# Expert slot counting in the routing stage: bf16 one-hots fed straight to the position matmuls, running totals on GpSimd and, for the drain trips, on VectorE

A Trainium2 kernel in raw Bass, reviewed for correctness before it was run.

## The reference

~~~python
import numpy as np
import jax
import jax.numpy as jnp
def _softmax(x, axis=-1):
    return jax.nn.softmax(x, axis=axis)
def _gelu(x):
    return jax.nn.gelu(x, approximate=True)
def _silu(x):
    return jax.nn.silu(x)
def _sigmoid(x):
    return jax.nn.sigmoid(x)
def _layernorm(x, axis=-1, eps=1e-05):
    m = jnp.mean(x, axis=axis, keepdims=True)
    v = jnp.var(x, axis=axis, keepdims=True)
    return (x - m) / jnp.sqrt(v + eps)
def _scatter_add(tgt, idx, src, axis=0):
    return tgt.at[idx].add(src)
def _segment_sum(src, seg, n):
    return jax.ops.segment_sum(src, seg, n)
kernel_name = 'mk_seq_preln_d1_jaxref_r8_7ce3b1'
def setup_inputs(seed: int=0):
    np.random.seed(seed)
    _w = jnp.asarray
    def _L0_attn_setup():
        import jax, jax.numpy as jnp
        import numpy as np
        B, T, D, H = (4, 256, 128, 16)
        HEAD_DIM = D // H
        LOCAL_WINDOW = 64
        def _rotate_half(t):
            t1, t2 = jnp.split(t, 2, axis=-1)
            return jnp.concatenate([-t2, t1], axis=-1)
        def _apply_rope(q, k):
            Tq, d = (q.shape[2], q.shape[3])
            half = d // 2
            theta = 1.0 / 10000.0 ** (jnp.arange(half, dtype=jnp.float32) / half)
            pos = jnp.arange(Tq, dtype=jnp.float32)
            freqs = pos[:, None] * theta[None, :]
            freqs = jnp.concatenate([freqs, freqs], axis=-1)
            cos = jnp.cos(freqs)[None, None]
            sin = jnp.sin(freqs)[None, None]
            q = q * cos + _rotate_half(q) * sin
            k = k * cos + _rotate_half(k) * sin
            return (q, k)
        key = jax.random.key(seed)
        k1, k2, k3 = jax.random.split(key, 3)
        x = jax.random.normal(k1, (B, T, D), dtype=jnp.float32)
        Wqkv = jax.random.normal(k2, (D, 3 * D), dtype=jnp.float32) * 0.02
        Wout = jax.random.normal(k3, (D, D), dtype=jnp.float32) * 0.02
        return {'x': x, 'Wqkv': Wqkv, 'Wout': Wout}
    _L0_attn_in = _L0_attn_setup()
    def _L0_ffn_setup():
        import jax, jax.numpy as jnp
        import numpy as np
        B, S, D = (2, 256, 128)
        E, G, K = (32, 8, 4)
        H, SH = (256, 256)
        CAP_FACTOR = 1.25
        def _l2norm(v):
            n = jnp.linalg.norm(v, axis=-1, keepdims=True)
            return v / jnp.maximum(n, 1e-12)
        key = jax.random.key(seed)
        ks = jax.random.split(key, 10)
        x = jax.random.normal(ks[0], (B, S, D), jnp.float32)
        group_centroids = jax.random.normal(ks[1], (G, D), jnp.float32) * 0.02
        expert_centroids = jax.random.normal(ks[2], (E, D), jnp.float32) * 0.02
        bias = jnp.zeros((E,), jnp.float32)
        sd_in = 1.0 / np.sqrt(D).astype(np.float32)
        sd_h = 1.0 / np.sqrt(H).astype(np.float32)
        wg = jax.random.normal(ks[3], (E, D, H), jnp.float32) * sd_in
        wu = jax.random.normal(ks[4], (E, D, H), jnp.float32) * sd_in
        wd = jax.random.normal(ks[5], (E, H, D), jnp.float32) * sd_h
        sg = jax.random.normal(ks[6], (D, SH), jnp.float32) * sd_in
        su = jax.random.normal(ks[7], (D, SH), jnp.float32) * sd_in
        sd_w = jax.random.normal(ks[8], (SH, D), jnp.float32) * sd_h
        return dict(x=x, group_centroids=group_centroids, expert_centroids=expert_centroids, bias=bias, wg=wg, wu=wu, wd=wd, sg=sg, su=su, sd=sd_w)
    _L0_ffn_in = _L0_ffn_setup()
    _d = {'L0_attn_x': _L0_attn_in['x'], 'L0_attn_Wqkv': _L0_attn_in['Wqkv'], 'L0_attn_Wout': _L0_attn_in['Wout'], 'L0_ffn_group_centroids': _L0_ffn_in['group_centroids'], 'L0_ffn_expert_centroids': _L0_ffn_in['expert_centroids'], 'L0_ffn_bias': _L0_ffn_in['bias'], 'L0_ffn_wg': _L0_ffn_in['wg'], 'L0_ffn_wu': _L0_ffn_in['wu'], 'L0_ffn_wd': _L0_ffn_in['wd'], 'L0_ffn_sg': _L0_ffn_in['sg'], 'L0_ffn_su': _L0_ffn_in['su'], 'L0_ffn_sd': _L0_ffn_in['sd']}
    _x0 = _d['L0_attn_x']
    _d['L0_attn_x'] = jax.random.normal(jax.random.fold_in(jax.random.key(seed), 1), (4, 1024, 128), dtype=_x0.dtype)
    del _x0
    return _d
def reference(L0_attn_x, L0_attn_Wqkv, L0_attn_Wout, L0_ffn_group_centroids, L0_ffn_expert_centroids, L0_ffn_bias, L0_ffn_wg, L0_ffn_wu, L0_ffn_wd, L0_ffn_sg, L0_ffn_su, L0_ffn_sd):
    def _L0_attn_ref(x, Wqkv, Wout):
        import jax, jax.numpy as jnp
        import numpy as np
        B, T, D, H = (4, 256, 128, 16)
        HEAD_DIM = D // H
        LOCAL_WINDOW = 64
        def _rotate_half(t):
            t1, t2 = jnp.split(t, 2, axis=-1)
            return jnp.concatenate([-t2, t1], axis=-1)
        def _apply_rope(q, k):
            Tq, d = (q.shape[2], q.shape[3])
            half = d // 2
            theta = 1.0 / 10000.0 ** (jnp.arange(half, dtype=jnp.float32) / half)
            pos = jnp.arange(Tq, dtype=jnp.float32)
            freqs = pos[:, None] * theta[None, :]
            freqs = jnp.concatenate([freqs, freqs], axis=-1)
            cos = jnp.cos(freqs)[None, None]
            sin = jnp.sin(freqs)[None, None]
            q = q * cos + _rotate_half(q) * sin
            k = k * cos + _rotate_half(k) * sin
            return (q, k)
        Bx, Tx, C = x.shape
        h, d, w = (H, HEAD_DIM, LOCAL_WINDOW)
        qkv = x @ Wqkv
        q, k, v = jnp.split(qkv, 3, axis=-1)
        q = q.reshape(Bx, Tx, h, d).transpose(0, 2, 1, 3)
        k = k.reshape(Bx, Tx, h, d).transpose(0, 2, 1, 3)
        v = v.reshape(Bx, Tx, h, d).transpose(0, 2, 1, 3)
        q, k = _apply_rope(q, k)
        idx = jnp.arange(Tx)
        dist = idx[None, :] - idx[:, None]
        allowed = (dist <= 0) & (dist >= -(w - 1))
        scores = jnp.einsum('bhqd,bhkd->bhqk', q, k) / jnp.sqrt(jnp.float32(d))
        scores = jnp.where(allowed[None, None], scores, -jnp.inf)
        weights = jax.nn.softmax(scores, axis=-1)
        out = jnp.einsum('bhqk,bhkd->bhqd', weights, v)
        out = out.transpose(0, 2, 1, 3).reshape(Bx, Tx, C)
        return out @ Wout
    def _L0_ffn_ref(x, group_centroids, expert_centroids, bias, wg, wu, wd, sg, su, sd):
        import jax, jax.numpy as jnp
        import numpy as np
        B, S, D = (2, 256, 128)
        E, G, K = (32, 8, 4)
        H, SH = (256, 256)
        CAP_FACTOR = 1.25
        def _l2norm(v):
            n = jnp.linalg.norm(v, axis=-1, keepdims=True)
            return v / jnp.maximum(n, 1e-12)
        b, s, d = x.shape
        xf = x.reshape(-1, d)
        N = xf.shape[0]
        shared = jax.nn.silu(xf @ sg) * (xf @ su) @ sd
        xn = _l2norm(xf)
        group_scores = xn @ _l2norm(group_centroids).T
        n_top_groups = max(1, G // 2)
        _, top_group_idx = jax.lax.top_k(group_scores, n_top_groups)
        expert_scores = xn @ _l2norm(expert_centroids).T + bias
        expert_to_group = jnp.arange(E) // (E // G)
        sel = jnp.zeros((N, G), xf.dtype).at[jnp.arange(N)[:, None], top_group_idx].set(1.0)
        group_mask = sel[:, expert_to_group]
        masked = expert_scores * group_mask + (1.0 - group_mask) * -1000000000.0
        top_scores, top_idx = jax.lax.top_k(masked, K)
        gates = jax.nn.softmax(top_scores, axis=-1)
        capacity = max(1, int(N / E * K * CAP_FACTOR))
        flat_e = top_idx.reshape(-1)
        flat_g = gates.reshape(-1)
        tok = jnp.repeat(jnp.arange(N), K)
        onehot = jax.nn.one_hot(flat_e, E, dtype=jnp.int32)
        pos = jnp.cumsum(onehot, axis=0)[jnp.arange(N * K), flat_e] - 1
        keep = pos < capacity
        e_s = jnp.where(keep, flat_e, E)
        p_s = jnp.where(keep, pos, 0)
        buf = jnp.zeros((E + 1, capacity, d), xf.dtype).at[e_s, p_s].set(xf[tok])[:E]
        h = jax.nn.silu(jnp.einsum('ecd,edh->ech', buf, wg)) * jnp.einsum('ecd,edh->ech', buf, wu)
        out_e = jnp.einsum('ech,ehd->ecd', h, wd)
        gathered = out_e[flat_e, jnp.minimum(pos, capacity - 1)]
        contrib = gathered * (flat_g * keep.astype(xf.dtype))[:, None]
        routed = jnp.zeros_like(xf).at[tok].add(contrib)
        return (shared + routed).reshape(b, s, d)
    x = L0_attn_x
    x = x + _L0_attn_ref(_layernorm(x, axis=-1), L0_attn_Wqkv, L0_attn_Wout)
    x = x + _L0_ffn_ref(_layernorm(x, axis=-1), L0_ffn_group_centroids, L0_ffn_expert_centroids, L0_ffn_bias, L0_ffn_wg, L0_ffn_wu, L0_ffn_wd, L0_ffn_sg, L0_ffn_su, L0_ffn_sd)
    return x
_drawn_inputs = setup_inputs
def setup_inputs(seed=0):
    import zlib
    import numpy as np
    out = dict(_drawn_inputs(seed))
    spreads = {'L0_ffn_bias': (0.0, 0.1)}
    factors = {}
    for name, (base, spread) in spreads.items():
        noise = np.random.default_rng([zlib.crc32(name.encode()), seed]).standard_normal(out[name].shape)
        drawn = base * np.exp(spread * noise) if base else spread * noise
        out[name] = jnp.asarray(drawn.astype(out[name].dtype))
    for name, factor in factors.items():
        out[name] = (out[name] * factor).astype(out[name].dtype)
    return out
~~~

## The kernel before

This version passed the check below.

Parts that the change does not touch are left out, as marked.

~~~python
from collections import namedtuple
from contextlib import ExitStack
import concourse.bass as bass
from concourse import mybir
F32 = mybir.dt.float32
F32R = mybir.dt.float32r
BF16 = mybir.dt.bfloat16
U32 = mybir.dt.uint32
ALU = mybir.AluOpType
ACT = mybir.ActivationFunctionType
AX = mybir.AxisListType
P = 128
H, DH, WIN = 16, 8, 64
HALF = DH // 2
STRIP = 64
NS = P // STRIP
NG = H // NS
NPART = 6
Q_SLOTS = ((0, 1, 3), (3, 1, 2), (5, 1, 1))
K_SLOTS = ((1, 2, 3), (0, 4, 2), (2, 1, 1))
PEN_ROW = NPART * DH
PW = 2 * P
NX = 4
NU = PW // P * H // 4
NEG = -1e30
NE, NGR, TOPG, TOPK = 32, 8, 4, 4
EPG = NE // NGR
FF = 256
EPS = 1e-5
# ... lines 30 to 32 left out
def constants(N, T):
# ... lines 34 to 40 left out
    kb = np.arange(P)[None, :]
    head_rows = np.zeros((P, NG), np.float32)
    for s in range(NS):
        for part in range(2):
            head_rows[STRIP * s + part * NG:STRIP * s + (part + 1) * NG] = np.eye(NG)
    fields = {
# ... lines 47 to 50 left out
        "head_rows": head_rows,
        "zero": np.zeros((P, 1)),
        "pen": np.where(p % STRIP == PEN_ROW, NEG, 0.0)[:, None],
        "numbers": np.tile(np.arange(NE), (P, 1)),
        "first": np.tile(np.arange(NE) * (cap // P), (P, 1)),
        "limit": np.tile((np.arange(NE) + 1) * cap, (P, 1)),
# ... lines 57 to 64 left out
    return np.concatenate([np.asarray(a, np.float32) for a in fields.values()], 1), where, cap
def block_kernel(nc, x, w_qkv, w_out, group_c, expert_c, bias, w_g, w_u, w_d, s_g, s_u, s_d, const, out, where, cap):
    BT, T, D = x.shape
    N = BT * T
    NT = N // P
    NP = N // PW
    NSLOT = NE * cap
    ST = cap // P
    ROW = D + 2
    OOB = float(1 << 20)
    QK_SCALE = float(DH) ** -0.5
    CH = cap // 2
    TAB = where["cos"][0]
    NM = N // 512
    DRAIN = 3
    EARLY = 6
    NR = 16
    CSTEPS = 2
    SUMS = NT // 2
    PE_SUMS = tuple(range(2, SUMS, 3))
    DVE_SUMS = tuple(q for q in range(SUMS) if q not in PE_SUMS)
    GROUPS = ((0, 2), (2, 4), (4, 12), (12, 20), (20, 28), (28, 32))
    def group_of(n):
        return [g for g, (first, last) in enumerate(GROUPS) if first <= 2 * n < last][0]
    NB = 3
    NZERO = 32
    FILL_ROWS = (0, 64, P)
    NFILL = 16
    FIRST_FILLS = 0
    assert FILL_ROWS[1] * ST >= PW
    assert D == P and cap % P == 0 and NT % 2 == 0 and H * DH == D and T % PW == 0 and T // PW == NX
    x_v = x.rearrange("b (t p) d -> p (b t) d", p=P)
    out_v = out.rearrange("b (t p) d -> p (b t) d", p=P)
    slots_d = nc.dram_tensor("expert_slots", [NSLOT, ROW], F32, kind="Internal").ap()
    pairs_d = nc.dram_tensor("pair_results", [N * TOPK, D], F32, kind="Internal").ap()
    q_d = nc.dram_tensor("rotated_queries", [NP, NPART, DH, NS, NG * PW], BF16, kind="Internal").ap()
    k_d = nc.dram_tensor("rotated_keys", [NP, NPART, DH, NS, NG * (WIN + PW)], BF16, kind="Internal").ap()
    slots_v = slots_d.rearrange("(e p j) c -> e p (j c)", p=P, j=ST)
    pairs_v = pairs_d.rearrange("(p t k) d -> t p (k d)", p=P, k=TOPK)
    with ExitStack() as ctx:
        def sb(name, shape, dt=F32, stack=None):
            return (stack or ctx).enter_context(nc.sbuf_tensor(name, shape, dt))
        def sem(name):
            return ctx.enter_context(nc.semaphore(name))
        bank_pairs = [ctx.enter_context(nc.psum_tensor(f"banks{i}", [P, 2, 512], F32)) for i in range(4)]
# ... lines 110 to 113 left out
        cst = sb("cst", [P, TAB])
        def field(name):
            at, n = where[name]
            return cst[:, at:at + n]
        ident = field("ident")
        numbers = field("numbers")
        pair = field("pair")
        wqkv = sb("wqkv", [P, 3 * D])
        wp = sb("wp", [P, 2, D])
# ... lines 123 to 159 left out
        rec = sb("rec", [P, 2, H])
        on = sb("on", [P, 2, D])
        oT = sb("oT", [P, PW])
        xfe = sb("xfe", [P, NB, 2, TOPK, ROW])
        sc = sb("sc", [P, 2, NGR + NE])
        es = sb("es", [P, 2, NE])
        es2 = sb("es2", [P, 2, NE])
        gm8 = sb("gm8", [P, 2, 8])
        gi8 = sb("gi8", [P, 2, 8], U32)
        geq = sb("geq", [P, 2, NGR, TOPG])
        gsel = sb("gsel", [P, 2, NGR])
        gpen = sb("gpen", [P, 2, NGR])
        em8 = sb("em8", [P, 2, 8])
        ei8 = sb("ei8", [P, 2, 8], U32)
        ed4 = sb("ed4", [P, 2, TOPK])
        ex4 = sb("ex4", [P, 2, TOPK])
        exs = sb("exs", [P, 2])
        exr = sb("exr", [P, 2])
        oh = sb("oh", [P, 2, TOPK, NE])
        sum2 = sb("sum2", [P, NE])
        marks = sb("marks", [P, 2, 3, NE], BF16)
        over = sb("over", [P, 2, NE])
        place = sb("place", [P, 2, NE])
        ohp = sb("ohp", [P, 2, TOPK, NE])
        sidx = sb("sidx", [P, NB, 2, TOPK], U32)
        sgw = sb("sgw", [P, FF])
        suw = sb("suw", [P, FF])
        sdw = sb("sdw", [P, 2, D])
        wgu = sb("wgu", [P, 2, 2, FF])
        wdn = sb("wdn", [P, 2, 2, D])
        zero = sb("zero", [P, TOPK * D])
        xg = sb("xg", [P, 2, ST, ROW])
        ypair = sb("ypair", [P, 2, ST, 2])
        yidx = sb("yidx", [P, 2, ST], U32)
        with ExitStack() as attention_only:
            qS = sb("qS", [P, NX, NG, PW], BF16, attention_only)
            kS = sb("kS", [P, NX, NG, WIN + PW], BF16, attention_only)
            pt = sb("pt", [P, NU, 512], F32, attention_only)
            vals = sb("vals", [P, 2, 2, 2, H, 32], F32, attention_only)
# ... lines 199 to 209 left out
        p2_scores exp_done pv_done pv_evac pvT_done recip onorm oT_done oT_evac wout_done x1_ready ln2 powers_set w_pow off2_ready unit_ready xf_ready xf_copied
        xfT_done xfT_evac router_done sc_ready route gate_exp gate_done marks_added sel_ready acc_ready pos_done
        pos_read slots slot_ready sh_gu sh_act sh_mul sh_down sh_added
        xgT_done xgT_hi xgT_lo wgu_hi wgu_lo gu_done h_act h_mul down_done y_evac ypair_ready yidx_ready half_sum comb_step sum_done sum_out stored""".split()
        S = namedtuple("Semaphores", names)(*[sem(n) for n in names])
# ... lines 215 to 230 left out
        def lagged_steps(eng, step, count, ahead):
            FIRST = 3
            LAST = FIRST + (count - 1 - FIRST) // 2 * 2
# ... lines 234 to 245 left out
        def _(sp):
# ... lines 247 to 260 left out
            def zero_pairs(i):
                per = NT // NZERO
                sp.dma_start(pairs_d.rearrange("(p t k) d -> p t (k d)", p=P, k=TOPK)[:, i * per:(i + 1) * per],
                             zero[:, :].unsqueeze(1).broadcast_to([P, per, TOPK * D])).then_inc(S.zeroed, 16)
            def fill_slots(piece):
                part, i = piece // NFILL, piece % NFILL
# ... lines 267 to 269 left out
                sp.dma_start(rows, xg[0:(hi - lo) // 2, :, :, :].rearrange("p r j c -> p (r j c)").unsqueeze(1)
                             .broadcast_to([(hi - lo) // 2, per, 2 * ST * ROW])).then_inc(filled[part], 16)
            def write_part(m, a):
                for w, (to, (first, step, count), lead) in enumerate(((q_d, Q_SLOTS[a], WIN), (k_d, K_SLOTS[a], 0))):
# ... lines 274 to 276 left out
                    sp.dma_start(rows, parts[:, m % 2, a, w, lead:].unsqueeze(1)
                                 .broadcast_to([P, count, WIN + PW - lead])).then_inc(S.qk_written, 16)
            sp.wait_ge(S.fill_done, 3)
            for piece in range(FIRST_FILLS):
# ... lines 281 to 362 left out
        def _(pool):
# ... lines 364 to 372 left out
            def first_power(group):
                first, last = GROUPS[group]
                pool.wait_ge(S.ve1_ready, group + 1)
                pool.wait_ge(S.cent_len, 1)
                g.tensor_tensor(pn[:, first:last], ve1[:, first:last], mhalf[:, 0:last - first], ALU.pow).then_inc(S.n_pow, 1)
            first_power(0)
            first_power(1)
# ... lines 380 to 384 left out
            def step(n, f, p, s, w, r, z):
                y = z - 1 if z is not None and 0 < z and z - 1 + 4 < NP else None
                def dispatch(m, j, k):
                    g.indirect_dma_start(
                        out=slots_d, out_offset=bass.IndirectOffsetOnAxis(ap=sidx[:, m % NB, j, k:k + 1], axis=0),
                        in_=xfe[:, m % NB, j, k, :], in_offset=None, bounds_check=NSLOT - 1,
                        oob_is_err=False).then_inc(dispatched[m % NB], 16)
                def paced(maxima_done):
                    if p is not None:
                        pool.wait_ge(S.p1_reduced, NU * p + maxima_done)
                        hold(pool)
                if f is not None and f < 3:
                    first_power(f + 2)
                if f == 0:
                    g.memset(zero[:, :], 0.0).then_inc(S.zero_done, 1)
                    g.memset(xT_all[:, 0:WIN], 0.0).then_inc(S.fills, 1)
                    g.memset(mp[:, :, :, :], 0.0).then_inc(S.fills, 1)
                    g.memset(vals[:, :, :, :, :, :].rearrange("p x j b h c -> p (x j b h c)"), 0.0).then_inc(S.vals_zero, 1)
                    pool.wait_ge(S.vals_zero, 1)
                    g.memset(vals[:, :, :, :, :, DH:DH + 1], 1.0).then_inc(S.fills, 1)
                if f == 2:
                    first_power(5)
                def counted():
                    pool.wait_ge(S.sel_ready, r + 1)
                    if r == 0:
                        pool.wait_ge(S.casts, 6)
                    wait(pool, S.acc_ready, r)
                    m = marks[:, r % 2]
                    g.tensor_tensor(sum2[:, :], m[:, 1], m[:, 2], ALU.add).then_inc(S.marks_added, 1)
                    pool.wait_ge(S.marks_added, r + 1)
                    wait(pool, S.pos_done, r)
                    g.tensor_tensor(marks[:, 1 - r % 2, 0], m[:, 0], sum2[:, :], ALU.add).then_inc(S.acc_ready, 1)
                def ready(m):
                    if m < len(FILL_ROWS) - 1:
                        pool.wait_ge(filled[m], 16 * NFILL)
                    pool.wait_ge(S.xf_copied, m + 1)
                    pool.wait_ge(S.xf_ready, 2 * m + 2)
                    pool.wait_ge(S.gate_done, 2 * m + 2)
                    pool.wait_ge(S.slot_ready, m + 1)
                    hold(pool)
                def behind(signal, value):
                    pool.wait_ge(signal, value)
                    hold(pool)
                def lengths_raised():
                    pool.wait_ge(S.ln2, 6 * w + 6)
                    if w == 0:
                        pool.wait_ge(S.powers_set, 3)
                    wait(pool, S.xf_ready, 2 * (w - 1))
                    wait(pool, S.unit_ready, w - 1)
                    g.tensor_tensor(pout[:, w % 2], pin[:, :, :], powers[:, :, :], ALU.pow).then_inc(S.w_pow, 1)
                if p is None and z is not None:
# ... lines 436 to 444 left out
                        behind(S.exp_done, NU * s + 4)
                    elif w is not None:
                        behind(S.oT_evac, w + 1)
                    dispatch(z, 0, 1)
                    if w is not None:
                        behind(S.x1_ready, w + 1)
                    dispatch(z, 0, 2)
                    if w is not None:
                        lengths_raised()
                    elif r is not None:
                        behind(S.sc_ready, r + 1)
                    dispatch(z, 0, 3)
                    if s is not None:
                        behind(S.exp_done, NU * s + 6)
                    dispatch(z, 1, 0)
                    if s is not None:
                        behind(S.exp_done, NU * s + 8)
                    dispatch(z, 1, 1)
                    if r is not None:
                        counted()
                    for k in range(2, TOPK):
                        dispatch(z, 1, k)
                    return
                if y is not None:
                    behind(S.slot_ready, z + 1)
                    dispatch(y, 1, 0)
                    paced(4)
                    dispatch(y, 1, 1)
                    if f is not None:
                        behind(S.rope_sum, f + 1)
                    elif s is not None:
                        behind(S.exp_done, NU * s + 4)
                    dispatch(y, 1, 2)
                    paced(6)
                    dispatch(y, 1, 3)
                if z is not None:
                    ready(z)
                    if w is not None:
                        behind(S.x1_ready, w + 1)
                    dispatch(z, 0, 0)
                    if f is not None:
                        behind(S.split_mid, f + 1)
                    else:
                        behind(S.exp_done, NU * s + 6)
                    dispatch(z, 0, 1)
# ... lines 490 to 493 left out
                if r is not None:
                    counted()
                if z is not None:
                    dispatch(z, 0, 3)
            attention_steps(step)
            pool.wait_ge(S.zeroed, 16 * NZERO)
            def scatter(e, c, more):
                pool.wait_ge(S.yidx_ready, e + 1)
                for j in range(ST):
                    if j == 3 and more:
                        pool.wait_ge(S.h_mul, 4 * e + 8)
                    pool.wait_ge(S.y_evac, ST * e + (j + 1))
                    hold(pool)
                    g.indirect_dma_start(
                        out=pairs_d, out_offset=bass.IndirectOffsetOnAxis(ap=yidx[:, c, j:j + 1], axis=0),
                        in_=yout[:, c, j, :], in_offset=None, bounds_check=N * TOPK - 1,
                        oob_is_err=False).then_inc(y_sent[c], 16)
            with pool.Fori(0, NE // 2 - 1) as i:
                for c in range(2):
# ... lines 513 to 516 left out
        def _(act):
# ... lines 518 to 529 left out
            def step(n, f, p, s, w, r, z):
# ... lines 531 to 572 left out
                if z is not None:
                    act.wait_ge(S.route, 16 * z + 15)
                    wait(act, S.gate_done, 2 * z)
                    for j in range(2):
# ... lines 577 to 588 left out
                if f is not None:
# ... lines 590 to 594 left out
                    else:
                        if f == 0:
                            act.wait_ge(S.const_loaded, 16)
                        a.copy(lead, field("zero").unsqueeze(2).broadcast_to([P, 3, WIN])).then_inc(S.key_lead, 1)
                    if f == 0:
                        act.wait_ge(S.cent_len, 3)
# ... lines 601 to 610 left out
                if f == 0:
                    act.wait_ge(S.strip_fill, 2)
                    a.copy(kS[:, 0, :, 0:WIN], field("pen").unsqueeze(2).broadcast_to([P, NG, WIN])).then_inc(S.strip_pen, 1)
                if r is not None:
                    a.copy(xfe[:, r % NB, :, :, D:D + 1],
# ... lines 616 to 641 left out
                if f == 1:
                    a.copy(pick[:, :, :], field("head_rows").unsqueeze(2).broadcast_to([P, NG, P])).then_inc(S.pick_cast, 1)
                exponentials(1, 1)
                if p is not None:
# ... lines 646 to 689 left out
        def _(pe):
# ... lines 691 to 693 left out
            def shared_gate_up(m, halves=(0, 1)):
# ... lines 695 to 699 left out
                for h in halves:
                    cols = slice(h * P, (h + 1) * P)
                    wait(pe, S.sh_act, 2 * m + (h - 1) if m else 0)
                    mm(bank[h][:, :], sgw[:, cols], xfT_all[:, m * 512:(m + 1) * 512], start=True, stop=True).then_inc(S.sh_gu, 1)
                    wait(pe, S.sh_mul, 2 * m + (h - 1) if m else 0)
                    mm(bank[2 + h][:, :], suw[:, cols], xfT_all[:, m * 512:(m + 1) * 512], start=True, stop=True)\
                      .then_inc(S.sh_gu, 1)
# ... lines 707 to 718 left out
            def step(n, f, p, s, w, r, z):
# ... lines 720 to 832 left out
                def routed():
                    pe.wait_ge(S.xfT_evac, r + 1)
                    for j in range(2):
                        at = PW + j * (NGR + NE)
                        last = mm(bank[5][:, at:at + NGR + NE], xfT_all[:, r * PW + j * P:r * PW + (j + 1) * P],
                                  centT[:, :], start=True, stop=True)
                    last.then_inc(S.router_done, 1)
                if f is not None and s is None:
                    norm_turned()
                    projection_swapped()
                    projection()
                if p is not None:
                    first_scores(0, 0)
                if w is not None:
                    weighted_values(w, 1, 1)
                if f is not None and s is not None:
                    norm_turned()
                if s is not None:
                    second_scores(0, 0)
                if w is not None:
                    pe.wait_ge(S.pv_evac, 2 * w + 2)
                    pe.wait_ge(S.mT_evac, min(w + 2, NP))
                    wait(pe, S.x1_ready, w)
                    for j in range(2):
                        for q in range(4):
                            last = nc.tensor.transpose(bank[6 + j][:, q * P:(q + 1) * P], pvT[:, j, q * P:(q + 1) * P],
                                                       ident)
                        last.then_inc(S.pvT_done, 1)
                if z is not None:
                    pe.wait_ge(S.sel_ready, z + 1)
                    wait(pe, S.acc_ready, z)
                    pe.wait_ge(S.v_evac, 3 * min(z + 4, NP))
                    both = bank[4][:, 0:2 * NE].rearrange("p (j e) -> p j e", j=2)
                    m = marks[:, z % 2]
                    mm(both, before_b[:, :], m[:, 1:3], start=True, stop=False, skip_group_check=True)
                    mm(both, ones_b[:, :], m[:, 0:1].broadcast_to([P, 2, NE]), start=False, stop=False,
                       skip_group_check=True)
                    mm(both[:, 1], ones_b[:, :], m[:, 1], start=False, stop=True, skip_group_check=True)\
                      .then_inc(S.pos_done, 1)
                if w == NP - 1:
                    tokens_turned()
                    shared_gate_up(0, (0,))
                    routed()
                if r == NP - 1:
                    shared_down(0)
                    shared_gate_up(1, (1,))
                if f is not None and s is not None:
                    projection_swapped()
                if p is not None:
                    first_scores(0, 1)
                if f is not None and s is not None:
                    projection()
                if s is not None:
                    second_scores(0, 1)
                if w is not None:
                    pe.wait_ge(S.onorm, w + 1)
                    for j in range(2):
# ... lines 890 to 900 left out
                if w is not None:
                    pe.wait_ge(S.oT_evac, w + 1)
                    for j in range(2):
                        last = mm(bank[7][:, PW + j * D:PW + (j + 1) * D], oT[:, j * P:(j + 1) * P], wout[:, :],
                                  start=True, stop=True)
                    last.then_inc(S.wout_done, 1)
                if w == NP - 1:
# ... lines 908 to 1010 left out
        def _(dve):
            v = nc.vector
            v.memset(ones_b[:, :], 1.0).then_inc(S.casts, 1)
            def statistics(first, last):
                for t in range(first, last):
                    v.bn_stats(st1[:, t], x_all[:, t, :]).then_inc(S.st1_done, 1)
                for t in range(first, last):
                    dve.wait_ge(S.st1_done, t + 1)
                    hold(dve)
                    v.bn_aggr(mv1[:, t], st1[:, t]).then_inc(S.mv1_done, 1)
            def variances(group):
                first, last = GROUPS[group]
                dve.wait_ge(S.mv1_done, last)
                var = mv1[:, first:last, 1]
                v.scalar_tensor_tensor(ve1[:, first:last], var, EPS, var, ALU.add, ALU.max).then_inc(S.ve1_ready, 1)
            def offsets(group):
                first, last = GROUPS[group]
                dve.wait_ge(S.n_pow, group + 1)
                v.scalar_tensor_tensor(off1[:, first:last], mv1[:, first:last, 0], -1.0, pn[:, first:last], ALU.mult, ALU.mult)\
                 .then_inc(S.off1_ready, 1)
            dve.wait_ge(S.x_first, 16)
            statistics(*GROUPS[0])
            variances(0)
            dve.wait_ge(S.wqkv_loaded, 16)
            for w in range(2):
                given = wqkv[:, w * D:(w + 1) * D].rearrange("p (g s c i) -> p c i s g", s=NS, c=2, i=HALF)
                into = wsw[:, w].rearrange("p (c i s g) -> p c i s g", c=2, i=HALF, s=NS)
                for c in range(2):
                    v.tensor_copy(into[:, c], given[:, 1 - c]).then_inc(S.swapped, 1)
                v.tensor_copy(wp[:, w].rearrange("p (d s g) -> p d s g", s=NS, g=NG),
                              wqkv[:, w * D:(w + 1) * D].rearrange("p (g s d) -> p d s g", s=NS, d=DH))\
                 .then_inc(S.swapped, 1)
            offsets(0)
            statistics(*GROUPS[1])
            variances(1)
            dve.wait_ge(S.const_loaded, 16)
            for copy in (v.tensor_copy(ident_b[:, :], ident),
                         v.tensor_copy(before_b[:, :], field("before")),
                         v.tensor_copy(maskq_b[:, :], field("maskq")),
                         v.tensor_copy(eye2_b[:, :], field("eye2")),
                         v.tensor_copy(marks[:, 0, 0], field("first"))):
                copy.then_inc(S.casts, 1)
            offsets(1)
            def shared_product(m, halves=(0, 1)):
                for h in halves:
                    dve.wait_ge(S.sh_act, 2 * m + (h + 1))
                    dve.wait_ge(S.sh_gu, 4 * m + (2 * h + 2))
                    v.tensor_tensor(sact[:, m % 2, h], sact[:, m % 2, h], bank[2 + h][:, :], ALU.mult).then_inc(S.sh_mul, 1)
            def shared_add(m):
                dve.wait_ge(S.sh_down, m + 1)
                xs = x_all[:, 4 * m:4 * m + 4, :]
                v.tensor_tensor(xs, xs, bank[6 + m % 2][:, :].rearrange("p (t d) -> p t d", d=D), ALU.add)\
                 .then_inc(S.sh_added, 1)
            def step(n, f, p, s, w, r, z):
                row = lambda t: x_all[:, t, :]
                by_group = lambda ap: ap.rearrange("p j (g e) -> p j g e", g=NGR)
                by_head = lambda bk: bk[:, :].rearrange("p (h d) -> p h d", h=H)
                def maxima(j, c):
                    dve.wait_ge(S.p1_scores, NU * p + 4 * j + NS * (c + 1))
                    v.tensor_reduce(mx[:, j, :, 4 * c:4 * c + 4], bank_pairs[0][:, :, :].rearrange("p s (c j) -> p s c j", c=4),
                                    AX.X, ALU.max).then_inc(S.p1_reduced, NS)
                top = mx[:, :, :, :].rearrange("p j s g -> p (j s) g")
                minus_part = lambda part: mp[:, :, :, part * NG:(part + 1) * NG].rearrange("p j s g -> p (j s) g")
# ... lines 1074 to 1082 left out
                def rotate():
# ... lines 1084 to 1086 left out
                    if f == 1:
                        dve.wait_ge(S.x_loaded, 16)
                    group = GROUPS[f + 2] if f < 2 else None
                    if f == 0:
                        statistics(group[0], group[0] + 5)
                    if f == 0:
                        dve.wait_ge(S.tab_loaded, 16)
                    for q, (t, bk, done) in ((1, (tb, bank[5], S.rope_s)), (0, (ta, bank[4], S.rope_c))):
                        dve.wait_ge(S.proj_done, 2 * f + 2 - q)
                        v.tensor_tensor(t[:, :, :], bk[:, :].rearrange("p (c t) -> p c t", c=2),
                                        tabs[:, q:q + 1, at:at + PW].broadcast_to([P, 2, PW]), ALU.mult).then_inc(done, 1)
                        if group and q:
                            begin = group[0] + (5 if f == 0 else 0)
# ... lines 1100 to 1102 left out
                    wait(dve, S.split_hi, f)
                    v.tensor_tensor(rr[:, :, :], ta[:, :, :], tb[:, :, :], ALU.add).then_inc(S.rope_sum, 1)
                    if f == 0:
                        statistics(group[0] + 7, group[1])
# ... lines 1107 to 1119 left out
                def normalise():
# ... lines 1121 to 1125 left out
                    v.tensor_tensor(on[:, :, :].rearrange("p j (h d) -> p j h d", h=H), sums[:, :, :, 0:DH],
                                    rec[:, :, :].unsqueeze(3).broadcast_to([P, 2, H, DH]), ALU.mult).then_inc(S.onorm, 1)
                def add_attention():
                    dve.wait_ge(S.wout_done, w + 1)
# ... lines 1130 to 1141 left out
                def lengths():
                    var = mv2[:, w % 2, :, 1]
                    dve.wait_ge(S.ln2, 6 * w + 4)
                    wait(dve, S.w_pow, w)
                    v.tensor_scalar(pin[:, 0:2], var.unsqueeze(1).broadcast_to([P, 2, 2]), EPS, None, ALU.add).then_inc(S.ln2, 1)
                    v.tensor_scalar(pin[:, 2], var, float(D), 1e-24 * EPS, ALU.mult, ALU.max).then_inc(S.ln2, 1)
                def second_norm():
# ... lines 1149 to 1153 left out
                def scores():
# ... lines 1155 to 1162 left out
                    v.tensor_tensor(es[:, :, :], sc[:, :, NGR:NGR + NE],
                                    bias_b[:, :].unsqueeze(1).broadcast_to([P, 2, NE]), ALU.add).then_inc(S.route, 1)
                def groups():
                    for j in range(2):
                        hold(dve)
                        v.max(gm8[:, j], sc[:, j, 0:NGR]).then_inc(S.route, 1)
                    for j in range(2):
                        dve.wait_ge(S.route, 16 * r + 2 + j)
                        hold(dve)
                        v.max_index(gi8[:, j], gm8[:, j], sc[:, j, 0:NGR]).then_inc(S.route, 1)
                    dve.wait_ge(S.route, 16 * r + 5)
                    v.tensor_tensor(geq[:, :, :, :],
                                    numbers[:, 0:NGR].unsqueeze(1).unsqueeze(3).broadcast_to([P, 2, NGR, TOPG]),
                                    gi8[:, :, 0:TOPG].unsqueeze(2).broadcast_to([P, 2, NGR, TOPG]), ALU.is_equal)\
                     .then_inc(S.route, 1)
                    dve.wait_ge(S.route, 16 * r + 6)
                    v.tensor_reduce(gsel[:, :, :], geq[:, :, :, :], AX.X, ALU.add).then_inc(S.route, 1)
                def masked():
                    dve.wait_ge(S.route, 16 * r + 7)
                    v.tensor_scalar(gpen[:, :, :], gsel[:, :, :], 1e9, -1e9, ALU.mult, ALU.add).then_inc(S.route, 1)
                    v.tensor_tensor(by_group(es2[:, :, :]), by_group(es[:, :, :]),
                                    gsel[:, :, :].unsqueeze(3).broadcast_to([P, 2, NGR, EPG]), ALU.mult)\
                     .then_inc(S.route, 1)
                    dve.wait_ge(S.route, 16 * r + 9)
                    v.tensor_tensor(by_group(es[:, :, :]), by_group(es2[:, :, :]),
                                    gpen[:, :, :].unsqueeze(3).broadcast_to([P, 2, NGR, EPG]), ALU.add)\
                     .then_inc(S.route, 1)
                def experts():
                    dve.wait_ge(S.route, 16 * r + 10)
                    for j in range(2):
                        hold(dve)
                        v.max(em8[:, j], es[:, j]).then_inc(S.route, 1)
                    for j in range(2):
                        dve.wait_ge(S.route, 16 * r + 11 + j)
                        hold(dve)
                        v.max_index(ei8[:, j], em8[:, j], es[:, j]).then_inc(S.route, 1)
                    wait(dve, S.gate_exp, 2 * r)
                    v.tensor_tensor(ed4[:, :, :], em8[:, :, 0:TOPK], em8[:, :, 0:1].broadcast_to([P, 2, TOPK]),
                                    ALU.subtract).then_inc(S.route, 1)
                def mark():
                    dve.wait_ge(S.route, 16 * r + 14)
                    v.tensor_tensor(oh[:, :, :, :], numbers.unsqueeze(1).unsqueeze(1).broadcast_to([P, 2, TOPK, NE]),
                                    ei8[:, :, 0:TOPK].unsqueeze(3).broadcast_to([P, 2, TOPK, NE]), ALU.is_equal)\
                     .then_inc(S.route, 1)
                    dve.wait_ge(S.route, 16 * r + 16)
                    wait(dve, S.pos_done, r - 1)
                    wait(dve, S.acc_ready, r - 1)
                    with nc.allow_low_precision("zeros and ones"):
                        v.tensor_reduce(marks[:, r % 2, 1:3], oh[:, :, :, :].rearrange("p j k e -> p j e k"), AX.X,
                                        ALU.add).then_inc(S.sel_ready, 1)
                def places():
                    dve.wait_ge(S.pos_done, z + 1)
                    both = bank[4][:, 0:2 * NE].rearrange("p (j e) -> p j e", j=2)
                    v.tensor_tensor(over[:, :, :], both, field("limit").unsqueeze(1).broadcast_to([P, 2, NE]), ALU.is_ge)\
                     .then_inc(S.slots, 1)
                    dve.wait_ge(S.slots, 2 * z + 1)
                    v.scalar_tensor_tensor(place[:, :, :], over[:, :, :], OOB, both, ALU.mult, ALU.add)\
                     .then_inc(S.pos_read, 1)
                def chosen():
                    dve.wait_ge(S.pos_read, z + 1)
                    v.tensor_tensor(ohp[:, :, :, :], oh[:, :, :, :],
                                    place[:, :, :].unsqueeze(2).broadcast_to([P, 2, TOPK, NE]), ALU.mult).then_inc(S.slots, 1)
                    dve.wait_ge(S.slots, 2 * z + 2)
                    wait(dve, dispatched[z % NB], 16 * 2 * TOPK * (z // NB))
                    with nc.allow_low_precision("one whole number and zeros"):
                        v.tensor_reduce(sidx[:, z % NB], ohp[:, :, :, :], AX.X, ALU.add).then_inc(S.slot_ready, 1)
                def gates():
                    dve.wait_ge(S.gate_exp, 2 * z + 2)
                    v.reciprocal(exr[:, :], exs[:, :]).then_inc(S.gate_done, 1)
                    dve.wait_ge(S.gate_done, 2 * z + 1)
                    v.tensor_tensor(xfe[:, z % NB, :, :, D + 1], ex4[:, :, :],
                                    exr[:, :].unsqueeze(2).broadcast_to([P, 2, TOPK]), ALU.mult).then_inc(S.gate_done, 1)
                def at(m, operation, *args):
                    if m is not None:
# ... lines 1237 to 1275 left out
                if f == 2:
                    statistics(*GROUPS[5])
                    variances(5)
                at(p, minus)
                at(w, lengths)
                if w == NP - 1:
                    shared_product(0)
                else:
                    at(r, scores)
                    at(r, groups)
                if not filling:
                    at(f, low)
                if f == 2:
                    offsets(4)
                    offsets(5)
                at(r, masked)
                at(r, experts)
                at(r, mark)
                if w == NP - 1:
                    shared_product(1, (0,))
                if r == NP - 1:
                    shared_product(2)
                    shared_add(1)
            attention_steps(step)
            for m in range(DRAIN, EARLY):
                shared_product(m)
                shared_add(m - 1)
            shared_add(EARLY - 1)
            def combine(i, q):
                c = q % (NR // 2)
                dve.wait_ge(r_arrived[c], 16 * (q // (NR // 2) + 1))
                if q == 0:
                    dve.wait_ge(S.sh_added, NM)
                two = results[c]
                v.tensor_tensor(two[:, :, 0:2], two[:, :, 0:2], two[:, :, 2:TOPK], ALU.add).then_inc(S.half_sum, 1)
                xp = x_all[:, 2 * q:2 * q + 2, :]
                for k in range(2):
                    dve.wait_ge(S.half_sum, i + 1)
                    if k:
                        dve.wait_ge(S.comb_step, CSTEPS * i + 1)
                    v.tensor_tensor(xp, xp, two[:, :, k], ALU.add).then_inc(S.comb_step, 1)
            def expert_step(en, e, ed):
                def times_up(ch):
# ... lines 1319 to 1359 left out
_INS = ["L0_attn_x", "L0_attn_Wqkv", "L0_attn_Wout", "L0_ffn_group_centroids", "L0_ffn_expert_centroids",
        "L0_ffn_bias", "L0_ffn_wg", "L0_ffn_wu", "L0_ffn_wd", "L0_ffn_sg", "L0_ffn_su", "L0_ffn_sd"]
def kernel(**inputs):
# ... lines 1363 to 1368 left out
    for name in _INS:
        a = _np.ascontiguousarray(inputs[name])
        arrays[f"in_{name}_dram"] = a
        args.append(nc.dram_tensor(f"in_{name}_dram", a.shape, _mybir.dt.from_np(a.dtype), kind="ExternalInput").ap())
# ... lines 1373 to 1375 left out
    args.append(nc.dram_tensor("constants_dram", const.shape, _mybir.dt.float32, kind="ExternalInput").ap())
    args.append(nc.dram_tensor("out_0_dram", shape, _mybir.dt.float32, kind="ExternalOutput").ap())
# ... lines 1378 to 1381 left out
~~~

## The change

The change takes VectorE's strided reduction of the one-hots off the routing path. `oh` becomes bf16, and TensorE accumulates the position counts directly from its four choice planes, so the matmuls can start as soon as `oh` is written. GpSimd builds the per-partition totals with three adds into `oh2`, `oh3` and `sum2`, and keeps the running total in `sofar`. In the last three trips, where `p` is None and GpSimd is busy with dispatches, VectorE forms `sum2` and advances `sofar` itself.

~~~diff
--- before.py
+++ after.py
@@ -79,8 +79,9 @@
     DRAIN = 3
     EARLY = 6
     NR = 16
     CSTEPS = 2
+    LAST = 3
     SUMS = NT // 2
     PE_SUMS = tuple(range(2, SUMS, 3))
     DVE_SUMS = tuple(q for q in range(SUMS) if q not in PE_SUMS)
     GROUPS = ((0, 2), (2, 4), (4, 12), (12, 20), (20, 28), (28, 32))
@@ -174,11 +175,13 @@
         ed4 = sb("ed4", [P, 2, TOPK])
         ex4 = sb("ex4", [P, 2, TOPK])
         exs = sb("exs", [P, 2])
         exr = sb("exr", [P, 2])
-        oh = sb("oh", [P, 2, TOPK, NE])
+        oh = sb("oh", [P, 2, TOPK, NE], BF16)
+        oh2 = sb("oh2", [P, TOPK, NE])
+        oh3 = sb("oh3", [P, 2, NE])
         sum2 = sb("sum2", [P, NE])
-        marks = sb("marks", [P, 2, 3, NE], BF16)
+        sofar = sb("sofar", [P, 2, NE], BF16)
         over = sb("over", [P, 2, NE])
         place = sb("place", [P, 2, NE])
         ohp = sb("ohp", [P, 2, TOPK, NE])
         sidx = sb("sidx", [P, NB, 2, TOPK], U32)
@@ -404,17 +407,20 @@
                     g.memset(vals[:, :, :, :, :, DH:DH + 1], 1.0).then_inc(S.fills, 1)
                 if f == 2:
                     first_power(5)
                 def counted():
-                    pool.wait_ge(S.sel_ready, r + 1)
+                    pool.wait_ge(S.route, 16 * r + 16)
                     if r == 0:
                         pool.wait_ge(S.casts, 6)
                     wait(pool, S.acc_ready, r)
-                    m = marks[:, r % 2]
-                    g.tensor_tensor(sum2[:, :], m[:, 1], m[:, 2], ALU.add).then_inc(S.marks_added, 1)
-                    pool.wait_ge(S.marks_added, r + 1)
+                    g.tensor_tensor(oh2[:, :, :], oh[:, 0], oh[:, 1], ALU.add).then_inc(S.marks_added, 1)
+                    pool.wait_ge(S.marks_added, 3 * r + 1)
+                    g.tensor_tensor(oh3[:, :, :], oh2[:, 0:2], oh2[:, 2:TOPK], ALU.add).then_inc(S.marks_added, 1)
+                    pool.wait_ge(S.marks_added, 3 * r + 2)
+                    g.tensor_tensor(sum2[:, :], oh3[:, 0], oh3[:, 1], ALU.add).then_inc(S.marks_added, 1)
+                    pool.wait_ge(S.marks_added, 3 * r + 3)
                     wait(pool, S.pos_done, r)
-                    g.tensor_tensor(marks[:, 1 - r % 2, 0], m[:, 0], sum2[:, :], ALU.add).then_inc(S.acc_ready, 1)
+                    g.tensor_tensor(sofar[:, 1 - r % 2], sofar[:, r % 2], sum2[:, :], ALU.add).then_inc(S.acc_ready, 1)
                 def ready(m):
                     if m < len(FILL_ROWS) - 1:
                         pool.wait_ge(filled[m], 16 * NFILL)
                     pool.wait_ge(S.xf_copied, m + 1)
@@ -459,10 +465,8 @@
                     dispatch(z, 1, 0)
                     if s is not None:
                         behind(S.exp_done, NU * s + 8)
                     dispatch(z, 1, 1)
-                    if r is not None:
-                        counted()
                     for k in range(2, TOPK):
                         dispatch(z, 1, k)
                     return
                 if y is not None:
@@ -858,18 +862,20 @@
                             last = nc.tensor.transpose(bank[6 + j][:, q * P:(q + 1) * P], pvT[:, j, q * P:(q + 1) * P],
                                                        ident)
                         last.then_inc(S.pvT_done, 1)
                 if z is not None:
-                    pe.wait_ge(S.sel_ready, z + 1)
+                    pe.wait_ge(S.route, 16 * z + 16)
                     wait(pe, S.acc_ready, z)
                     pe.wait_ge(S.v_evac, 3 * min(z + 4, NP))
                     both = bank[4][:, 0:2 * NE].rearrange("p (j e) -> p j e", j=2)
-                    m = marks[:, z % 2]
-                    mm(both, before_b[:, :], m[:, 1:3], start=True, stop=False, skip_group_check=True)
-                    mm(both, ones_b[:, :], m[:, 0:1].broadcast_to([P, 2, NE]), start=False, stop=False,
+                    for k in range(TOPK):
+                        mm(both, before_b[:, :], oh[:, :, k], start=(k == 0), stop=False, skip_group_check=True)
+                    mm(both, ones_b[:, :], sofar[:, z % 2].unsqueeze(1).broadcast_to([P, 2, NE]), start=False, stop=False,
                        skip_group_check=True)
-                    mm(both[:, 1], ones_b[:, :], m[:, 1], start=False, stop=True, skip_group_check=True)\
-                      .then_inc(S.pos_done, 1)
+                    for k in range(TOPK):
+                        last = mm(both[:, 1], ones_b[:, :], oh[:, 0, k], start=False, stop=(k == TOPK - 1),
+                                  skip_group_check=True)
+                    last.then_inc(S.pos_done, 1)
                 if w == NP - 1:
                     tokens_turned()
                     shared_gate_up(0, (0,))
                     routed()
@@ -1047,9 +1053,9 @@
             for copy in (v.tensor_copy(ident_b[:, :], ident),
                          v.tensor_copy(before_b[:, :], field("before")),
                          v.tensor_copy(maskq_b[:, :], field("maskq")),
                          v.tensor_copy(eye2_b[:, :], field("eye2")),
-                         v.tensor_copy(marks[:, 0, 0], field("first"))):
+                         v.tensor_copy(sofar[:, 0], field("first"))):
                 copy.then_inc(S.casts, 1)
             offsets(1)
             def shared_product(m, halves=(0, 1)):
                 for h in halves:
@@ -1200,17 +1206,21 @@
                     v.tensor_tensor(ed4[:, :, :], em8[:, :, 0:TOPK], em8[:, :, 0:1].broadcast_to([P, 2, TOPK]),
                                     ALU.subtract).then_inc(S.route, 1)
                 def mark():
                     dve.wait_ge(S.route, 16 * r + 14)
+                    wait(dve, S.pos_done, r)
+                    wait(dve, S.marks_added, 3 * r - 2 if r <= NP - LAST else 0)
                     v.tensor_tensor(oh[:, :, :, :], numbers.unsqueeze(1).unsqueeze(1).broadcast_to([P, 2, TOPK, NE]),
                                     ei8[:, :, 0:TOPK].unsqueeze(3).broadcast_to([P, 2, TOPK, NE]), ALU.is_equal)\
                      .then_inc(S.route, 1)
+                def counted():
                     dve.wait_ge(S.route, 16 * r + 16)
-                    wait(dve, S.pos_done, r - 1)
-                    wait(dve, S.acc_ready, r - 1)
-                    with nc.allow_low_precision("zeros and ones"):
-                        v.tensor_reduce(marks[:, r % 2, 1:3], oh[:, :, :, :].rearrange("p j k e -> p j e k"), AX.X,
-                                        ALU.add).then_inc(S.sel_ready, 1)
+                    v.tensor_reduce(sum2[:, :], oh[:, :, :, :].rearrange("p j k e -> p e (j k)"), AX.X, ALU.add)\
+                     .then_inc(S.marks_added, 1)
+                    dve.wait_ge(S.marks_added, 3 * (NP - LAST) + (r - NP + LAST + 1))
+                    wait(dve, S.pos_done, r)
+                    dve.wait_ge(S.acc_ready, r)
+                    v.tensor_tensor(sofar[:, 1 - r % 2], sofar[:, r % 2], sum2[:, :], ALU.add).then_inc(S.acc_ready, 1)
                 def places():
                     dve.wait_ge(S.pos_done, z + 1)
                     both = bank[4][:, 0:2 * NE].rearrange("p (j e) -> p j e", j=2)
                     v.tensor_tensor(over[:, :, :], both, field("limit").unsqueeze(1).broadcast_to([P, 2, NE]), ALU.is_ge)\
@@ -1290,8 +1300,10 @@
                     offsets(5)
                 at(r, masked)
                 at(r, experts)
                 at(r, mark)
+                if r is not None and p is None:
+                    counted()
                 if w == NP - 1:
                     shared_product(1, (0,))
                 if r == NP - 1:
                     shared_product(2)
~~~

## The check

The check is the build for the chip, then a run in the instruction-level simulator with its race detector on. The run must end, and the outputs must be finite and agree with the reference within bounds. The ways it can end:

A. it passes
B. a data race: two accesses to the same memory (SBUF, PSUM or DRAM) that nothing orders, a PSUM bank conflict among them
C. a semaphore race: a wait that different increments can meet, or an increment or clear that is not ordered with a wait and can change what the wait sees
D. deadlock or hang: instructions wait on each other for ever, whether the build finds the cycle, the simulator stops, or the run times out
E. NaN or inf turns up in an output or on the way
F. wrong values: finite, but they differ from the reference by more than the check allows
G. a read of memory that was never written or still holds another tile's data, or an access out of bounds
H. the build refuses the kernel: no space, an operand or instruction that the hardware rules do not allow, or a check of the builder such as low-precision accumulation
I. the chip stops the program with an error

## The review, before the run

NP = 4096/256 = 16. The waits imply that z, r, w, s and p are consecutive, so p = r + 3. GpSimd therefore counts r = 0..12 and VectorE counts r = 13, 14, 15, which matches `LAST = 3`. The `LAST` in `lagged_steps` is a local of that function.

**Handover of `sum2` and `marks_added` at r = 12 to 13 (least trust).**
- GpSimd at r = 12 raises `marks_added` to 37 (`oh2`), 38 (`oh3`) and 39 (`sum2`). It then reads `sum2` in the `sofar` add, which raises `acc_ready` to 13.
- VectorE at r = 13 waits in `mark()` for `3 * r - 2` = 37 and `pos_done` 13. The value 37 only protects `oh`.
- `counted()` then waits for `route` and at once issues `v.tensor_reduce(sum2[:, :], ...)`. The waits for `marks_added` 40 and `acc_ready` 13 come after that write.
- `pos_done` 13 does not help: TensorE at z = 12 waits only for `acc_ready` 12, which is GpSimd's r = 11.
- `w_pow` gives VectorE 14 at most. That is `lengths_raised` of w = 13, which must precede `counted()` in the same GpSimd trip.
- `dispatched[0]` ≥ 512 in `chosen()` covers tiles 0, 3, 6 and 9, and tile 9 was finished in an earlier GpSimd trip. The xfe slot for tile 13 needs tile 10, sent as `y` before `counted()` of r = 12.
- No shown wait orders GpSimd's write of `sum2` or its last read before VectorE's overwrite. In time they are probably far apart, but a detector that follows ordering should object.
- The semaphore has the same hole. VectorE's increment may land after 37 and satisfy GpSimd's wait for 38 before `oh3` is written. Waiting for `acc_ready` r before the reduce would close both holes.
- : At r = 14 and 15 both the `sum2` reader and writer are VectorE, and the wait for `route` 16r+16 before the reduce, raised in `mark()` after the previous trip's add, covers that add.

**`oh`.** It is written at r. TensorE's reads of r-1 end with `pos_done` r. GpSimd's read ends with `marks_added` 3(r-1)+1 = 3r-2. `chosen()` of z = r-1 runs on VectorE before `mark()`, and its own wait for `slots` 2z+2 covers its read of `oh`. Safe.

**`oh2`, `oh3`.** Only GpSimd touches them, with a wait after every add and `acc_ready` r at the start of each trip. Safe.

**`sofar`.** Trip r writes half 1-r%2, last read by TensorE at z = r-1 (`pos_done` r) and by the previous add (`acc_ready` r). TensorE at z waits for `acc_ready` z. VectorE waits for `acc_ready` r before its own add, so that handover is ordered. Half 0 starts from the sixth cast, as `marks` did.

**Counts.** `route` reaches 16r+16 with `oh`, and both new consumers wait for that. `marks_added` is 39 from GpSimd plus one per drain trip, so the waits are 40, 41 and 42. `sel_ready` has no increment left, and every shown wait on it was replaced.

**Deadlock.** VectorE's new wait for the first add of r-1 depends on GpSimd work from the previous trip, which waits on VectorE events that also precede it. No cycle found.

**PSUM.** One `start=True` clears bank 4, then three more `before_b` products, the `sofar` product and four `ones_b` products accumulate. Regions and bank reuse are unchanged.

**Shapes and dtypes.** `oh[:, :, k]` is [P, 2, 32] against `both`. `"p j k e -> p e (j k)"` merges at stride 32. The reduce writes fp32 `sum2`, so it needs no low-precision permission. Net SBUF use is unchanged: oh2 +512, oh3 +256, oh -512, and marks 384 to sofar 128 bytes per partition.

**Numerics.** One-hots are exact in bf16. `sofar` is at most 155 + 32 = 187, below 256, so it is exact.

Chances: A 0.22, B 0.43, C 0.26, D 0.03, E 0.01, F 0.02, G 0.01, H 0.02, I 0.00.

Forecast: B.

## The result

The version failed with a data race.

~~~text
RaceCondition: Single-core race (core 0)
WRITE(sum2) without proper synchronization with prior op READ(sum2) which is Pool instruction #184, but this WRITE is only synchronized with Pool instructions through #181.
Prior Instruction I-1187 :  PL TensorTensor wait:S[pos_done]>=12 out=[dt.bfloat16@sofar_set+32:[[64, 128], [1, 32]]] in=[dt.bfloat16@sofar_set:[[64, 128], [1, 32]], dt.float32@sum2_set:[[32, 128], [1, 32]]] op=AluOpType.add  update:S[acc_ready]++1
Current Instruction I-10266 : DVE TensorReduce wait:S[route]>=224 out=[dt.float32@sum2_set:[[32, 128], [1, 32]]] in=[dt.bfloat16@oh_set:[[256, 128], [1, 32], [32, 8]]] op=AluOpType.add axis=AxisListType.X  update:S[marks_added]++1
~~~

## The repair

A later version passed the same check. Against the failing version:

~~~diff
--- before.py
+++ after.py
@@ -1208,23 +1208,23 @@
                 def mark():
                     dve.wait_ge(S.route, 16 * r + 14)
                     wait(dve, S.pos_done, r)
                     wait(dve, S.marks_added, 3 * r - 2 if r <= NP - LAST else 0)
                     v.tensor_tensor(oh[:, :, :, :], numbers.unsqueeze(1).unsqueeze(1).broadcast_to([P, 2, TOPK, NE]),
                                     ei8[:, :, 0:TOPK].unsqueeze(3).broadcast_to([P, 2, TOPK, NE]), ALU.is_equal)\
                      .then_inc(S.route, 1)
                 def counted():
                     dve.wait_ge(S.route, 16 * r + 16)
+                    dve.wait_ge(S.acc_ready, r)
                     v.tensor_reduce(sum2[:, :], oh[:, :, :, :].rearrange("p j k e -> p e (j k)"), AX.X, ALU.add)\
                      .then_inc(S.marks_added, 1)
                     dve.wait_ge(S.marks_added, 3 * (NP - LAST) + (r - NP + LAST + 1))
                     wait(dve, S.pos_done, r)
-                    dve.wait_ge(S.acc_ready, r)
                     v.tensor_tensor(sofar[:, 1 - r % 2], sofar[:, r % 2], sum2[:, :], ALU.add).then_inc(S.acc_ready, 1)
                 def places():
                     dve.wait_ge(S.pos_done, z + 1)
                     both = bank[4][:, 0:2 * NE].rearrange("p (j e) -> p j e", j=2)
                     v.tensor_tensor(over[:, :, :], both, field("limit").unsqueeze(1).broadcast_to([P, 2, NE]), ALU.is_ge)\
                      .then_inc(S.slots, 1)
                     dve.wait_ge(S.slots, 2 * z + 1)
                     v.scalar_tensor_tensor(place[:, :, :], over[:, :, :], OOB, both, ALU.mult, ALU.add)\
                      .then_inc(S.pos_read, 1)
~~~

## Which parts matter

Each of these was run through the same check:

- only the part of the repair at lines 1217 to 1217 (from `v.tensor_reduce(sum2[:, :], oh[:, :, :, :].rearrange("p j k e -> p e (`) of the failing version: passed the check
- only the part of the repair at lines 1221 to 1221 (from `dve.wait_ge(S.acc_ready, r)`) of the failing version: failed with a data race, as before

## Why

**The fault.** In the version before, only GpSimd wrote and read `sum2`. The change gives it a second writer: in the trips where `r` is set and `p` is None, VectorE's new `counted()` reduces the one-hots into the same buffer.

~~~python
dve.wait_ge(S.route, 16 * r + 16)
v.tensor_reduce(sum2[:, :], oh[:, :, :, :].rearrange("p j k e -> p e (j k)"), AX.X, ALU.add)\
 .then_inc(S.marks_added, 1)
dve.wait_ge(S.marks_added, 3 * (NP - LAST) + (r - NP + LAST + 1))
wait(dve, S.pos_done, r)
dve.wait_ge(S.acc_ready, r)
~~~

The wait that proves GpSimd has finished with `sum2`, `acc_ready`, comes after the write it should guard.

**The two instructions.** The reported write waits for `S[route]>=224`. Since 16·13 + 16 = 224, it is VectorE's reduce at r = 13, the first one on that engine. The earlier read waits for `S[pos_done]>=12` and writes `sofar_set+32` from half 0. That is GpSimd's last add at r = 12, which writes half 1 - 12 % 2 = 1.

**What orders them.** GpSimd's `counted()` at r = 12 issues four adds:
- the `oh2` add, raising `marks_added` to 37;
- the `oh3` add, raising it to 38;
- the `sum2` add, raising it to 39;
- the `sofar` add, which reads `sum2` and raises `acc_ready` to 13.

In `mark()` at r = 13 VectorE waits for `3 * r - 2` = 37. This covers GpSimd's last read of `oh` and nothing later. The message says the write is synchronised only through Pool #181, while the read is #184. The gap of three fits the four adds in a row, with #181 as the `oh2` add; how the tool numbers instructions is not shown.

`pos_done` does not help. TensorE at z = 12 waits for `acc_ready` 12, which GpSimd raised at r = 11. The `route` wait concerns VectorE's own write of `oh`.

The write of `sum2` at r = 12 lies between those two adds, so it was unordered with VectorE's reduce as well. The tool named only the read.

**The repair.** It puts `dve.wait_ge(S.acc_ready, r)` in front of the reduce and removes the later copy. At r = 13 the value 13 is raised by the very add that reads `sum2`. That add itself waited for `marks_added` 39, so GpSimd's write is covered too. At r = 14 and 15 the value comes from VectorE's own previous add, the last reader of `sum2`.

The runs of parts decide. The added line alone passes, with the later wait still in place. Removing the later wait alone fails as before. The added line is the cure, and it is a real ordering rather than a silenced check. The removed line had become redundant, and its removal is no part of the cure.

**A second hole.** VectorE's reduce also increments `marks_added`. By the code, its increment could land at 37 and meet GpSimd's wait for 38 before `oh3` was written. The moved wait closes this too, because `acc_ready` 13 comes after all 39 GpSimd increments. No run shows whether the detector would have reported it (not run).

**Not settled.** Nothing shows that the two accesses came close in time, or that any value was wrong in the failing run.

## On a chip

The hazard is real on a chip by the Trainium skill's architecture overview ("The Big Picture"), which says that the engines run independently and that unsynchronised access to the same memory is a real hazard. By the code, a reduce that ran between GpSimd's write and read of `sum2` would make GpSimd add tile 13's counts in place of tile 12's, or a GpSimd write after the reduce would make VectorE add tile 12's counts a second time in place of tile 13's, so later tokens could get wrong slots. Whether the timing would ever let this happen is not shown.

## The review in hindsight

The forecast was right, for the right reason. The deciding step was to go to the one trip where `sum2` changes hands and put numbers on each wait: "The value 37 only protects `oh`." It then saw that `acc_ready` 13 was waited for only after the reduce, and that `pos_done` 13 reaches back only to GpSimd's r = 11. The tool message names that same pair of trips.

It also tested the indirect paths, `w_pow` and `dispatched`, before concluding that nothing else orders the two engines. The `w_pow` bound rests partly on lines left out above; the tool's "only synchronized with Pool instructions through #181" bears it out.

Its proposed cure, waiting for `acc_ready` r before the reduce, is the line that passes on its own. The semaphore hole it described follows from the code, but was not the first failure.

## What to carry to other kernels

When a change lets a second engine write a scratch buffer, work out the first trip of the handover with real semaphore values. Check that a wait before the first write reaches, directly or through another engine, the old owner's last access to that buffer; a wait on an earlier step of the same chain, or one placed after the write, does not order that access before the write. A wait added to protect one buffer, here `oh`, should not be taken to protect another that the same engine uses a few instructions later.
